# A change to a kernel

A Trainium2 kernel in raw Bass. Each change is traced through the code before it is run; then its result is given, and at the end why.

## The inputs

From the reference program:

~~~python
kernel_name = 'mk_decoder_postln_d2_seqx_r4_80c7e3'
~~~

The reference program's inputs, by name, type and shape:

~~~text
x: float32 [8, 256, 256]
ctx_1024: float32 [8, 120, 256]
L0_attn_kernel: float32 [3, 16, 256, 64]
L0_attn_WO: float32 [1, 1024, 256]
L0_xattn_Wq: float32 [256, 256]
L0_xattn_bq: float32 [256]
L0_xattn_Wk: float32 [256, 256]
L0_xattn_bk: float32 [256]
L0_xattn_Wv: float32 [256, 256]
L0_xattn_bv: float32 [256]
L0_xattn_Wo: float32 [256, 256]
L0_xattn_bo: float32 [256]
L0_ffn_w_gate: float32 [1024, 256]
L0_ffn_w_up: float32 [1024, 256]
L0_ffn_w_down: float32 [256, 1024]
L1_attn_ln1_g: float32 [256]
L1_attn_ln1_b: float32 [256]
L1_attn_ln2_g: float32 [256]
L1_attn_ln2_b: float32 [256]
L1_attn_Wq: float32 [256, 256]
L1_attn_bq: float32 [256]
L1_attn_Wk: float32 [256, 256]
L1_attn_bk: float32 [256]
L1_attn_Wv: float32 [256, 256]
L1_attn_bv: float32 [256]
L1_attn_Wi: float32 [256, 1]
L1_attn_bi: float32 [1]
L1_attn_Wf: float32 [256, 1]
L1_attn_bf: float32 [1]
L1_attn_Wo: float32 [256, 256]
L1_attn_bo: float32 [256]
L1_attn_W1: float32 [256, 768]
L1_attn_b1: float32 [768]
L1_attn_W2: float32 [768, 256]
L1_attn_b2: float32 [256]
L1_xattn_Wq: float32 [256, 256]
L1_xattn_bq: float32 [256]
L1_xattn_Wk1: float32 [256, 256]
L1_xattn_bk1: float32 [256]
L1_xattn_Wk2: float32 [256, 256]
L1_xattn_bk2: float32 [256]
L1_xattn_Wv1: float32 [256, 256]
L1_xattn_bv1: float32 [256]
L1_xattn_Wv2: float32 [256, 256]
L1_xattn_bv2: float32 [256]
L1_xattn_Wo: float32 [256, 256]
L1_xattn_bo: float32 [256]
L1_xattn_g0: float32 [256]
L1_xattn_beta0: float32 [256]
L1_xattn_g1: float32 [256]
L1_xattn_beta1: float32 [256]
L1_ffn_cn_w1: float32 [256, 256]
L1_ffn_cn_b1: float32 [256]
L1_ffn_cn_w2: float32 [256, 128]
L1_ffn_cn_b2: float32 [128]
L1_ffn_cn_w3: float32 [128, 64]
L1_ffn_cn_b3: float32 [64]
L1_ffn_cn_w4: float32 [64, 1]
L1_ffn_cn_b4: float32 [1]
L1_ffn_gc_w1: float32 [256, 128]
L1_ffn_gc_b1: float32 [128]
L1_ffn_gc_w2: float32 [128, 64]
L1_ffn_gc_b2: float32 [64]
L1_ffn_gc_w3: float32 [64, 1]
L1_ffn_gc_b3: float32 [1]
L1_ffn_adaptive_range: float32 [1]
~~~

## The kernel

This version passes the check below. Parts that the changes do not touch are left out, as marked.

~~~python
from contextlib import ExitStack
import concourse.bass as bass
from concourse import mybir
ALU = mybir.AluOpType
ACT = mybir.ActivationFunctionType
AX = mybir.AxisListType
F32 = mybir.dt.float32
BF16 = mybir.dt.bfloat16
P = 128
EPS = 1e-5
MAGIC = 12582912.0
COL_NAMES = ["L0_xattn_bq", "L0_xattn_bk", "L1_attn_ln1_g", "L1_attn_ln1_b", "L1_attn_ln2_g",
             "L1_attn_ln2_b", "L1_attn_b1", "L1_xattn_bq", "L1_xattn_bk1", "L1_xattn_bk2",
             "L1_xattn_g0", "L1_xattn_beta0", "L1_ffn_cn_b1", "L1_ffn_cn_b2", "L1_ffn_gc_b1"]
ROW_NAMES = ["L0_xattn_bv", "L0_xattn_bo", "L1_attn_bv", "L1_attn_bo", "L1_attn_b2",
# ... lines 16 to 18 left out
class Signal:
    def __init__(self, sem, per, before=0, stride=1):
        self.sem, self.per, self.before, self.stride = sem, per, before, stride
    def at(self, it, k):
        return it * self.per + self.before + self.stride * (k - 1) + 1
def first_pass(it):
    return isinstance(it, int) and it == 0
def decoder(nc, I, out):
    x = I["x"]
    B, S, D = x.shape
    M = I["ctxT"].shape[2]
    H, DH0 = I["L0_attn_kernel"].shape[1], I["L0_attn_kernel"].shape[3]
    DH = D // H
    KD = D // P
    NB = 2
    NI = B // NB
    T = NB * S // P
    TS = S // P
    N = NB * S
    J = H * DH0 // P
    HC = P // DH
    F0 = I["L0_ffn_w_gate"].shape[1]
    F1 = I["L1_attn_W1"].shape[1]
    C0, C1 = F0 // P, F1 // P
    G2 = I["L1_ffn_cn_w2"].shape[1]
    G3 = I["L1_ffn_cn_w3"].shape[1]
# ... lines 45 to 47 left out
    W0 = 1.0 / (DH0 * DH0 * H)
    with ExitStack() as es:
        def sb(name, shape, dt=F32):
            return es.enter_context(nc.sbuf_tensor(name, shape, dt))
        def signal(name, per=1):
            return Signal(es.enter_context(nc.semaphore(name)), per)
        def signals(name, steps, each=1):
            sem = es.enter_context(nc.semaphore(name))
            return {n: Signal(sem, each * len(steps), each * i) for i, n in enumerate(steps)}
        def signal_rounds(name, steps, rounds=1):
            sem = es.enter_context(nc.semaphore(name))
            return [Signal(sem, rounds * len(steps), i, len(steps)) for i in range(len(steps))]
        PS = es.enter_context(nc.psum_tensor("PS", [P, 8, 512], F32))
        def bank(n):
            return PS[:, n, :]
# ... lines 63 to 98 left out
        wq0 = sb("wq0", [P, KD, H * DH0])
        wk0 = sb("wk0", [P, KD, H * DH0])
        wv0 = sb("wv0", [P, KD, H * DH0])
# ... lines 102 to 120 left out
        cols = sb("cols", [P, I["cols"].shape[1]])
        col, first = {}, 0
        for n in COL_NAMES:
            width = I[n].shape[0] // P
# ... lines 125 to 128 left out
        rows = sb("rows", [P, len(ROW_NAMES), D])
        row = {n: rows[:, i, :] for i, n in enumerate(ROW_NAMES)}
# ... lines 131 to 149 left out
        turned_x = sb("turned_x", [P, KD, N])
        V, Q, K, E, R = 0, 4096, 8192, 12288, 16384
        work = sb("work", [P, R + 2240])
        v0 = view(work, V, P, [T, H * DH0])
# ... lines 154 to 164 left out
        vxp = sb("vxp", [M, NB, H // 2, 3, DH])
# ... lines 166 to 198 left out
        z_fi = sb("z_fi", [P, T, 2])
        za_fi = sb("za_fi", [P, T, 2])
        zl_fi = sb("zl_fi", [P, T, 2])
        log_fi = sb("log_fi", [P, T, 2])
        lf_wide = view(xh_room, 0, P, [T, P])
        bias_t = sb("bias_t", [P, T])
        decay = view(work, E + 1028, P, [NB, TS, S])
        den = sb("den", [P, T])
        dinv = sb("dinv", [P, T])
        gated = view(x5_room, 0, P, [T, D])
        mt = view(work, K, P, [C1, N])
        zm = view(xh_room, 0, P, [2, N])
        lm = view(x5_room, 0, P, [2, N])
        xr = view(work, K + 3072, P, [T, D])
        xb1 = xs["4"]
        q1 = view(x3_room, 0, P, [KD, N])
        k1m = [view(x1_room, 544 * i, P, [2, 2, M]) for i in range(2)]
        HP = HC // 2
        nmax1 = sb("nmax1", [M, 2, HP, 2])
        sum1 = sb("sum1", [M, 2, HP, 2])
        inv1 = sb("inv1", [M, 2, HP, 2])
        e1 = view(work, E, M, [2, HP, 2, S])
        v1p = sb("v1p", [M, 2, HP, 2, 2, DH])
        o1 = view(xh_room, 0, P, [KD, N])
        aff = gated
        norm_wide = {n: view(x1_room, 256 * i, P, [KD, P]) for i, n in enumerate(("L1_attn_ln1_b", "L1_xattn_beta0"))}
        FOLDED = ((m_w["Wv"], D, "L1_attn_ln1_g", "L1_attn_ln1_b", 0), (m_w["Wo"], D, "L1_attn_ln1_g", "L1_attn_ln1_b", 1),
                  (c_w["Wo"], D, "L1_xattn_g0", "L1_xattn_beta0", 4), (wfi, 2, "L1_attn_ln1_g", "L1_attn_ln1_b", 5))
        z1g = xs["z1"]
        z_now, z_twisted = view(work, E, P, [NB, KD, S]), view(work, E + 3072, P, [NB, KD, S])
        z_part = view(x1_room, 0, P, [NB, KD, S])
        x5_twisted = view(x2_room, 0, P, [T, D])
        h1 = view(work, E + 1024, P, [KD, N])
        h2 = view(work, E + 2048, P, [N])
        h3 = view(work, E + 2048 + N, G3, [N])
        tf = view(xh_room, 0, P, [NB, S])
        cpl = (view(xh_room, N, P, [NB, S]), view(work, R + 256, P, [NB, S]))
        mixed = view(work, R + 768, P, [NB, S])
        coef, cross_coef, out_coef = sb("coef", [P, T, 3]), sb("cross_coef", [P, T, 2]), sb("out_coef", [P, T, 2])
        n_w1m = sb("n_w1m", [P, D])
        sign = sb("sign", [P, 1])
        n_w4_wide = sb("n_w4_wide", [G3, P])
        gsum = sb("gsum", [P, KD, NB])
        gh1 = sb("gh1", [P, NB])
        gh2w = view(work, R, G3, [NB, P])
        gth = sb("gth", [P, NB])
        base = sb("base", [P, NB])
        wn = {"gate": view(late, 0, P, [KD, F0]), "up": view(late, 2048, P, [KD, F0]), "down": view(late, 4096, P, [C0, D])}
        x_in, xt_in = signal("x_in", 16), signal("xt_in", 16 * NB)
        ctx_in_s = signal("ctx_in", 16 * NB)
        got = {n: signal("got_" + n) for n in ("v0", "qk0", "o0", "x0", "ffn0", "ctx", "attn1", "x1", "ffn1",
                                               "cols", "rows")}
        out_sent = signal("out_sent", 16)
        filled = signal("filled")
        const_ready = signal("const_ready")
        zeroed = signal("zeroed")
        small_ready = signal("small_ready")
        w_summed = signal("w_summed")
        w_totalled = signal("w_totalled")
        w_scaled = signal("w_scaled")
        w_rounding = signal("w_rounding")
        w_rounded = signal("w_rounded")
        signs_done = signal("signs_done")
        TURNS = ("x1", "h", "m", "x4", "c0")
        turned, kept = signals("turned", TURNS, NB), signals("turn_kept", TURNS, NB)
        def signals_at(name, steps, each, places):
            sem = es.enter_context(nc.semaphore(name))
            return {n: Signal(sem, each, *places[n]) for n in steps}
        TAIL = {"z0": (10, 2), "z1": (11, 3), "5": (13, 2)}
        EARLY = {"1": (0, 1), "2": (2, 1), "3": (4, 1), "m": (6, 1), "4": (8, 1)}
        NORMS = {**EARLY, **TAIL, "out": (16, 1)}
        stats, aggr, var_ready, rstd_ready = (signals_at(n, NORMS, 18, NORMS) for n in ("stats", "aggr", "var_ready", "rstd_ready"))
        APPLIED = {**EARLY, "z0": (10, 1), "5": (12, 1), "out": (14, 1)}
        normed = signals_at("normed", APPLIED, 16, APPLIED)
        SUMS = {"1": (0, 1), "2": (2, 1), "3": (4, 1), "4": (6, 1), "z1": (8, 2), "5": (9, 2), "out": (12, 1)}
        summed = signals_at("summed", SUMS, 14, SUMS)
        v0_done, v0_kept = signal("v0_done", 2 * T), signal("v0_kept", 2 * T)
        q0_done, q0_kept = signal("q0_done", J), signal("q0_kept", J)
        k0_done, k0_kept = signal("k0_done", J), signal("k0_kept", J)
        U0 = J * NB
        s0_done, m0_done, p0_done = signal("s0_done", U0 * 2), signal("m0_done", U0 * 2), signal("p0_done", U0 * 2)
        i0_done, n0_done = signal("i0_done", U0), signal("n0_done", U0)
        t0_done = signal("t0_done", U0)
        t0_kept_v, t0_kept_a = signal("t0_kept_dve", U0), signal("t0_kept_act", U0)
        av0_done, o0_kept = signal("av0_done", U0), signal("o0_kept", J)
        y0_done = signal("y0_done", TS)
        kx_done, kx_kept, kxm_done = signal("kx_done"), signal("kx_kept"), signal("kxm_done", NB * KD)
        vx_done, vx_kept = signal("vx_done"), signal("vx_kept")
        k1_done, k1_kept, k1m_done = signal("k1_done", 2), signal("k1_kept", 2), signal("k1m_done", NB * KD)
        v1_done, v1_kept = signal("v1_done", 2), signal("v1_kept", 2)
        UX = NB * KD * TS
        qx_done, qx_kept = signal("qx_done", NB), signal("qx_kept", NB)
        sx_done, mx_done, dx_done, px_done = (signal(n, UX) for n in ("sx_done", "mx_done", "dx_done", "px_done"))
        tx_done, tx_kept = signal("tx_done", UX), signal("tx_kept", UX)
        avx_done, ix_done, ox_kept = (signal(n, NB * KD) for n in ("avx_done", "ix_done", "ox_kept"))
        xb_done, yx_done = signal("xb_done"), signal("yx_done", TS)
        a_max, a_clip, a_inv, a_scales, a_scale, a_tmp, a_q = signal_rounds(
# ... lines 296 to 313 left out
        den_done, dinv_done, gated_done = signal("den_done", T), signal("dinv_done", T), signal("gated_done", T)
        xm_done = signal("xm_done", T)
        z1_done, z1_kept, lm_done, mt_done = (signal(n, C1) for n in ("z1_done", "z1_kept", "lm_done", "mt_done"))
        xr_part, xr_done = signal("xr_part"), signal("xr_done")
        y4_done = signal("y4_done", TS)
        GX = NB * KD
        q1_done, q1_kept = signal("q1_done", NB), signal("q1_kept", NB)
        s1_done, m1_done, p1_done = (signal(n, GX * HC) for n in ("s1_done", "m1_done", "p1_done"))
        i1_done, v1p_done, av1_done = (signal(n, 2 * GX) for n in ("i1_done", "v1p_done", "av1_done"))
        o1_kept = signal("o1_kept", GX)
        o1_turned = signal("o1_turned", TS)
        z0g_done = signal("z0g_done", NB)
        y5_done, y5_biased = signal("y5_done", TS), signal("y5_biased", TS)
        x4b_done, z1g_done = signal("x4b_done"), signal("z1g_done", NB)
        folded = signal("folded")
        wide_ready, fold_scaled = signals_at("fold_pool", ("wide", "scaled"), 6, {"wide": (0, 1), "scaled": (2, 1)}).values()
        fold_done, fold_meaned = signals_at("fold_pe", ("done", "meaned"), 8, {"done": (0, 1), "meaned": (4, 1)}).values()
        x5_twist_done = signal("x5_twist_done", NB)
        CB = CYCLES * NB
        hh1_done, hh1x_done = signal("hh1_done", NB), signal("hh1x_done", NB)
        hh1_kept, hh2_done, hh2_kept, hh3_done, hh3_kept = (
            signal(n, CB) for n in ("hh1_kept", "hh2_done", "hh2_kept", "hh3_done", "hh3_kept"))
        tf_done, tf_tanh, cpl_done = (signal(n, CB) for n in ("tf_done", "tf_tanh", "cpl_done"))
        z_scaled, z_ready = signal("z_scaled", CB), signal("z_ready", CB - NB)
        z_freed = signal("z_freed", NB)
        mix_product, mix_plain, mix_ready = signal_rounds("mix_steps", ("product", "plain", "ready"), NB)
        coef_kept, coef_crossed, coef_ready, x5_scaled = signal_rounds("coef_steps", ("kept", "crossed", "ready", "x5 scaled"), NB)
        final_turned = signal("final_turned", NB)
        gg1_done, gg2_done, gg3_done = signal_rounds("gg_pe_steps", ("layer 1", "layer 2", "layer 3"), NB)
        gg1_kept, gg2_kept, gg3_tanh = signal_rounds("gg_act_steps", ("gelu 1", "gelu 2", "tanh"), NB)
        base_done = signal("base_done", NB)
        N_CONST = 13
        N_ZEROED = 1
        N_SMALL = 10
        N_COLS, N_ROWS = 3, 2
        blk = es.enter_context(nc.Block())
        def half_of(tile, g):
            return tile.rearrange("p h t (s e i) -> p (h t s) e i", e=2, i=64)[:, :, g, :]
        def by_tile(w, k):
            return w.rearrange("(k p) n -> p k n", k=k)
        def load_x(sp, it):
            if not first_pass(it):
                sp.wait_ge(normed["1"].sem, normed["1"].at(it - 1, NB))
            sp.dma_start(xa[:, :, :], x[it * NB:(it + 1) * NB].rearrange("b (t p) d -> p (b t) d", p=P)).then_inc(x_in.sem, 16)
        def load_turned_x(sp, it):
# ... lines 359 to 366 stand in the diff
            for b in range(NB):
                sp.dma_start(ctxt[:, :, b * M:(b + 1) * M], I["ctxT"][it * NB + b].rearrange("(k p) m -> p k m", p=P)
                             ).then_inc(ctx_in_s.sem, 16)
        def store(sp, it):
            sp.wait_ge(normed["out"].sem, normed["out"].at(it, NB))
# ... lines 372 to 383 stand in the diff
            for e in range(2):
                sp.dma_start(wo0[e * DH0:(e + 1) * DH0, :, :], wo[e]).then_inc(got["o0"].sem, 16)
            for n in xw_names:
                sp.dma_start(x0w[n][:, :, :], by_tile(I["L0_xattn_" + n], KD)).then_inc(got["x0"].sem, 16)
            for n, k in (("gate", KD), ("up", KD), ("down", C0)):
                sp.dma_start(wn[n][:, :, :], by_tile(I["L0_ffn_w_" + n], k)).then_inc(got["ffn0"].sem, 16)
            load_turned_x(sp, 1)
            sp.wait_ge(w_rounded.sem, 3)
            for n in ("Wk1", "Wk2", "Wv1", "Wv2"):
                sp.dma_start(c_w[n][:, :, :], by_tile(I["L1_xattn_" + n], KD)).then_inc(got["ctx"].sem, 16)
            for n in ("Wv", "Wo"):
                sp.dma_start(m_w[n][:, :, :], by_tile(I["L1_attn_" + n], KD)).then_inc(got["attn1"].sem, 16)
            sp.dma_start(w1[:, :, :], by_tile(I["L1_attn_W1"], KD)).then_inc(got["attn1"].sem, 16)
            sp.dma_start(w2[:, :, :], by_tile(I["L1_attn_W2"], C1)).then_inc(got["attn1"].sem, 16)
            for e, n in enumerate(("Wf", "Wi")):
                for k in range(KD):
                    sp.dma_start(wfi[:, k, e:e + 1], I["L1_attn_" + n][k * P:(k + 1) * P, :]).then_inc(got["attn1"].sem, 16)
            for n in ("Wq", "Wo"):
                sp.dma_start(c_w[n][:, :, :], by_tile(I["L1_xattn_" + n], KD)).then_inc(got["x1"].sem, 16)
            for t, n, k in ((n_w1, "cn_w1", KD), (n_w2, "cn_w2", KD), (g_w1, "gc_w1", KD)):
                sp.dma_start(t[:, :, :], by_tile(I["L1_ffn_" + n], k)).then_inc(got["ffn1"].sem, 16)
            for t, n in ((n_w3, "cn_w3"), (n_w4, "cn_w4"), (g_w2, "gc_w2"), (g_w3, "gc_w3")):
                sp.dma_start(t[:, :], I["L1_ffn_" + n]).then_inc(got["ffn1"].sem, 16)
            load_x(sp, 1)
            load_ctx(sp, 1)
            for it in range(1, NI - 1):
                load_turned_x(sp, it + 1)
                store(sp, it - 1)
# ... lines 412 to 419 stand in the diff
                for c in range(KD):
                    for ts in range(TS):
                        mm = pe.transpose(bank(TURN_BANK[name][b])[:, c * S + ts * P:c * S + (ts + 1) * P],
                                          src[:, TS * b + ts, c * P:(c + 1) * P], ident[:, :])
                mm.then_inc(turned[name].sem, 1)
            def turn_normed(it, name, src, b):
                pe.wait_ge(normed[{"x1": "1", "x4": "4"}.get(name, name)].sem, normed[{"x1": "1", "x4": "4"}.get(name, name)].at(it, b + 1))
                turn(it, name, src, b)
            def turn_sum3(it, b):
                pe.wait_ge(summed["3"].sem, summed["3"].at(it, b + 1))
                turn(it, "h", res, b)
            def project_columns(weight, b, n, src):
                for c in range(KD):
                    for k in range(KD):
                        mm = pe.matmul(bank(n)[:, c * S:(c + 1) * S], weight[:, k, c * P:(c + 1) * P],
                                       src[:, k, b * S:(b + 1) * S], start=(k == 0), stop=(k == KD - 1))
                return mm
            def project_batch(it, lhs, weight, kc, b, n):
                for t in range(TS * b, TS * b + TS):
                    mm = project_rows(it, lhs, weight, kc, D, t, n)
                return mm
            def project_rows(it, lhs, weight, kc, width, t, n):
                for k in range(kc):
                    mm = pe.matmul(bank(n)[:, (t % 2) * width:(t % 2 + 1) * width], lhs[:, k, t * P:(t + 1) * P],
                                   weight[:, k, :], start=(k == 0), stop=(k == kc - 1))
                return mm
            def total_weights():
                pe.wait_ge(w_summed.sem, 3)
                pe.matmul(bank(7)[:, 0:3], ones[:, :], w_sum[:, :], start=True, stop=True).then_inc(w_totalled.sem, 1)
            def values0(it, n):
                t, h = n // 2, n % 2
                if n == 0:
                    pe.wait_ge(xt_in.sem, xt_in.at(it, 16 * NB))
                    pe.wait_ge(vx_kept.sem, vx_kept.at(it - 1, 1))
                elif n > 1:
                    pe.wait_ge(v0_kept.sem, v0_kept.at(it, n))
                for k in range(KD):
                    mm = pe.matmul(bank(VALUE_FILL[n]), turned_x[:, k, t * P:(t + 1) * P],
                                   wv0[:, k, h * 512:(h + 1) * 512], start=(k == 0), stop=(k == KD - 1))
                mm.then_inc(v0_done.sem, 1)
            def queries0(it, j):
                if j == 0:
                    pe.wait_ge(v0_kept.sem, v0_kept.at(it, 2 * T))
                else:
                    pe.wait_ge(q0_kept.sem, q0_kept.at(it, j))
                for k in range(KD):
                    mm = pe.matmul(bank(7), wq0[:, k, j * P:(j + 1) * P], turned_x[:, k, :],
                                   start=(k == 0), stop=(k == KD - 1))
                mm.then_inc(q0_done.sem, 1)
            def keys0(it, j):
                if j == 0:
                    pe.wait_ge(q0_kept.sem, q0_kept.at(it, J))
                elif j == 4:
                    pe.wait_ge(p1_done.sem, p1_done.at(it - 1, GX * HC))
                elif j == 6:
                    pe.wait_ge(gg3_tanh.sem, gg3_tanh.at(it - 1, NB))
                elif j == 7:
                    pe.wait_ge(summed["out"].sem, summed["out"].at(it - 1, 1))
                else:
                    pe.wait_ge(k0_kept.sem, k0_kept.at(it, min(j, 4)))
                for k in range(KD):
                    mm = pe.matmul(bank(KEY_FILL[j]), wk0[:, k, j * P:(j + 1) * P], turned_x[:, k, :],
# ... lines 482 to 494 stand in the diff
                    mm.then_inc(v0_done.sem, 1)
                pe.wait_ge(got["qk0"].sem, 16 * 2 * KD)
                for j in range(J):
                    if j < 2:
                        pe.wait_ge(v0_kept.sem, 2 * T - 1 + j)
                    else:
                        pe.wait_ge(q0_kept.sem, j - 1)
                    for k in range(KD):
                        mm = pe.matmul(bank(7 - j % 2), wq0[:, k, j * P:(j + 1) * P], turned_x[:, k, :],
                                       start=(k == 0), stop=(k == KD - 1))
                    mm.then_inc(q0_done.sem, 1)
                for j in range(J):
                    if j < 2:
                        pe.wait_ge(q0_kept.sem, J - 1 + j)
                    else:
                        pe.wait_ge(k0_kept.sem, j - 1)
                    for k in range(KD):
                        mm = pe.matmul(bank(7 - j % 2), wk0[:, k, j * P:(j + 1) * P], turned_x[:, k, :],
                                       start=(k == 0), stop=(k == KD - 1))
                    mm.then_inc(k0_done.sem, 1)
            def scores0(it, u, last=None):
                j, b = u // NB, u % NB
                if u == 0:
                    pe.wait_ge(q0_kept.sem, q0_kept.at(it, J))
                    pe.wait_ge(k0_kept.sem, k0_kept.at(it, J - 2))
                elif u == 1:
                    if last is not None:
                        pe.wait_ge(tf_tanh.sem, tf_tanh.at(last, CB - 1))
                else:
                    pe.wait_ge(p0_done.sem, p0_done.at(it, 2 * (u - 1)))
                if u == NB * (J - 2):
                    pe.wait_ge(k0_kept.sem, k0_kept.at(it, J))
                for st in range(TS):
                    for hh in range(2):
                        rows = slice(hh * DH0, (hh + 1) * DH0)
                        mm = pe.matmul(bank(2 * (u % 2) + hh)[:, st * S:(st + 1) * S],
                                       q0[rows, j, b * S + st * P:b * S + (st + 1) * P],
                                       k0[rows, j, b, :], start=True, stop=True)
                        if st == TS - 1:
                            mm.then_inc(s0_done.sem, 1)
            def turn0(it, u):
                pe.wait_ge(n0_done.sem, n0_done.at(it, u + 1))
                if u == 0:
                    pe.wait_ge(k0_kept.sem, k0_kept.at(it, J - 1))
                if u > 0:
                    pe.wait_ge(t0_kept_v.sem, t0_kept_v.at(it, u))
                    pe.wait_ge(t0_kept_a.sem, t0_kept_a.at(it, u))
                for hh in range(2):
                    for tt in range(TS):
                        for st in range(TS):
                            for g in range(2):
                                rows, place = slice(64 * g, 64 * (g + 1)), 64 * ((hh * TS + tt) * TS + st)
                                mm = pe.transpose(bank(4 + g)[:, place:place + 64],
                                                  e0[rows, u % 2, st, hh, tt * P:(tt + 1) * P], ident[rows, rows])
                mm.then_inc(t0_done.sem, 1)
            def weigh0(it, u, last):
# ... lines 551 to 555 left out
                if u == 0:
                    pe.wait_ge(v0_kept.sem, v0_kept.at(it, 2 * T))
# ... lines 558 to 560 left out
                for tt in range(TS):
                    for hh in range(2):
                        mm = pe.matmul(bank(6)[hh * DH0:(hh + 1) * DH0, b * S:(b + 1) * S],
                                       v0[:, TS * b + tt, (2 * j + hh) * DH0:(2 * j + hh + 1) * DH0],
                                       e0t[:, u % 2, hh, tt, :], start=(tt == 0), stop=(tt == TS - 1))
                mm.then_inc(av0_done.sem, 1)
            def out0(it, t, lo, hi):
                if t == 0 and lo == 0:
                    if first_pass(it):
                        pe.wait_ge(got["o0"].sem, 16 * 2)
# ... lines 571 to 590 left out
            def context0_keys(it):
                pe.wait_ge(ctx_in_s.sem, ctx_in_s.at(it, 16 * NB))
                pe.wait_ge(k0_kept.sem, k0_kept.at(it, J))
                if first_pass(it):
                    pe.wait_ge(got["x0"].sem, 16 * len(xw_names))
# ... lines 596 to 599 left out
            def context1(it, kv):
                if first_pass(it) and kv == 0:
                    pe.wait_ge(got["ctx"].sem, 16 * 4)
# ... lines 603 to 614 left out
            def scores_x(it, n):
# ... lines 616 to 621 left out
                for g in range(2):
                    rows = slice(64 * g, 64 * (g + 1))
                    mm = pe.matmul(bank(SCORE_X[n % 2] + g)[:, 0:4 * M], qx[rows, c, b * S + st * P:b * S + (st + 1) * P],
                                   kxm[rows, n // 2 % 2, :, :], start=True, stop=True)
                mm.then_inc(sx_done.sem, 1)
            def turn_x(it, n):
# ... lines 628 to 632 left out
                for h in range(HC):
                    for g in range(2):
                        rows = slice(64 * g, 64 * (g + 1))
                        mm = pe.transpose(bank(4 + g)[0:M, h * 64:(h + 1) * 64], ex[rows, n % 2, h, :], ident[rows, rows])
                mm.then_inc(tx_done.sem, 1)
            def weigh_x(it, m, then=None):
                b, c = m // KD, m % KD
                pe.wait_ge(tx_kept.sem, tx_kept.at(it, 2 * m + 2))
                if m == 0:
                    pe.wait_ge(vx_kept.sem, vx_kept.at(it, 1))
                    if then is not None:
                        pe.wait_ge(v0_kept.sem, v0_kept.at(then, 2))
# ... lines 645 to 704 left out
            def fold_norms():
                pe.wait_ge(got["attn1"].sem, 16 * (4 + 2 * KD))
                pe.wait_ge(got["x1"].sem, 16 * 2)
# ... lines 708 to 767 left out
            def scores_1(it, n):
# ... lines 769 to 775 left out
                for kv in range(2):
                    for r in (n % HP, n % HP + 1):
                        rows = slice(32 * r, 32 * (r + 1))
                        mm = pe.matmul(bank(SCORE_1[r])[0:M, kv * S:(kv + 1) * S], k1m[g % 2][rows, kv, par, :],
                                       q1[rows, c, b * S:(b + 1) * S], start=True, stop=True)
# ... lines 781 to 840 left out
            def coupled_ffn(it, then=None):
                for step in STEPS:
                    for b, r in step:
                        if r == 0:
                            pe.wait_ge(normed["5"].sem, normed["5"].at(it, b + 1))
# ... lines 846 to 1010 left out
            def one_pass(it, last=None, then=None):
                attn0(it, last, then)
                cross0(it, then)
                ffn0(it, then)
                if first_pass(it):
                    fold_norms()
                    pe.wait_ge(folded.sem, len(FOLDED))
                    pe.wait_ge(got["ffn1"].sem, 16 * 7)
                    pe.wait_ge(small_ready.sem, N_SMALL)
                attn1(it, then)
                cross1(it, then)
                coupled_ffn(it, then)
            project_first()
            pe.wait_ge(const_ready.sem, N_CONST)
            pe.wait_ge(zeroed.sem, N_ZEROED)
            scores0(0, 0)
            one_pass(0, then=1)
            for it in range(1, NI - 1):
                one_pass(it, last=it - 1, then=it + 1)
            one_pass(NI - 1, last=NI - 2)
            turn_final(NI - 1, 1)
        @blk.scalar
        def _(act):
            def keep(it, name, b, scale=None, bias=None):
                n = TURN_BANK[name][b]
                act.wait_ge(turned[name].sem, turned[name].at(it, b + 1))
                if scale is None:
                    op = act.copy(turned_a[:, :, b * S:(b + 1) * S], bank(n).rearrange("p (c s) -> p c s", c=KD))
                else:
                    for c in range(KD):
                        op = act.activation(turned_a[:, c, b * S:(b + 1) * S], bank(n)[:, c * S:(c + 1) * S], ACT.Identity,
                                            scale=scale[:, c:c + 1], bias=bias[:, c:c + 1])
                op.then_inc(kept[name].sem, 1)
            def keep_queries(it, b, n, dst, bias, done, signal_kept):
                act.wait_ge(done.sem, done.at(it, b + 1))
                for c in range(KD):
                    op = act.activation(dst[:, c, b * S:(b + 1) * S], bank(n)[:, c * S:(c + 1) * S], ACT.Identity,
                                        bias=bias[:, c:c + 1])
                op.then_inc(signal_kept.sem, 1)
            def keep_v0(it, n):
                act.wait_ge(v0_done.sem, v0_done.at(it, n + 1))
                act.copy(v0[:, n // 2, n % 2 * 512:(n % 2 + 1) * 512], bank(VALUE_FILL[n])).then_inc(v0_kept.sem, 1)
            def keep_q0(it, j):
                act.wait_ge(q0_done.sem, q0_done.at(it, j + 1))
                act.mul(q0[:, j, :], bank(7), W0).then_inc(q0_kept.sem, 1)
            def keep_k0(it, j):
                act.wait_ge(k0_done.sem, k0_done.at(it, j + 1))
                act.copy(k0[:, j, :, :].rearrange("p b s -> p (b s)"), bank(KEY_FILL[j])).then_inc(k0_kept.sem, 1)
# ... lines 1059 to 1065 stand in the diff
                for j in range(J):
                    act.wait_ge(k0_done.sem, j + 1)
                    act.copy(k0[:, j, :, :].rearrange("p b s -> p (b s)"), bank(7 - j % 2)).then_inc(k0_kept.sem, 1)
            def exp0(it, u):
                for hh in range(2):
                    act.wait_ge(m0_done.sem, m0_done.at(it, 2 * u + hh + 1))
                    if u > 1:
                        act.wait_ge(t0_done.sem, t0_done.at(it, u - 1))
                    for st in range(TS):
                        op = act.activation(e0[:, u % 2, st, hh, :], bank(2 * (u % 2) + hh)[:, st * S:(st + 1) * S], ACT.Exp,
                                            bias=nmax0[:, u % 2, hh, st:st + 1], accum_out=sum0[:, u % 2, hh, st:st + 1])
                    op.then_inc(p0_done.sem, 1)
            def keep_e0t(it, u):
                act.wait_ge(t0_done.sem, t0_done.at(it, u + 1))
                act.copy(half_of(e0t[:, u % 2, :, :, :], 1), bank(5).rearrange("p (a i) -> p a i", i=64)).then_inc(t0_kept_a.sem, 1)
            def keep_o0(it, j):
                act.wait_ge(av0_done.sem, av0_done.at(it, NB * (j + 1)))
                act.copy(o0t[:, j, :], bank(6)).then_inc(o0_kept.sem, 1)
            def load_table(function):
                act.activation(table_probe[:, 0:1], minus_magic[:, 0:1], function, scale=0.0)
            def attn0(it, last=None):
                load_table(ACT.Exp)
                for u in range(U0 + 2):
                    if u < U0:
                        exp0(it, u)
                    if last is not None and u < 2:
                        keep_k0(it, J - 2 + u)
                    if u >= 2 and u % 2 == 1:
                        keep_o0(it, (u - 2) // 2)
                    if 1 <= u <= U0:
                        keep_e0t(it, u - 1)
            def cross0(it, then=None):
                def exp_x(n):
                    act.wait_ge(dx_done.sem, dx_done.at(it, n + 1))
                    act.activation(ex[:, n % 2, :, :], ex[:, n % 2, :, :], ACT.Exp).then_inc(px_done.sem, 1)
                keep(it, "x1", 0)
                if then is not None:
                    keep_v0(then, 0)
                keep_queries(it, 0, 4, qx, col["L0_xattn_bq"], qx_done, qx_kept)
                if then is not None:
                    keep_v0(then, 1)
                keep(it, "x1", 1)
                keep_queries(it, 1, 5, qx, col["L0_xattn_bq"], qx_done, qx_kept)
                exp_x(0)
                for n in range(UX):
# ... lines 1111 to 1116 left out
                    act.copy(ext[:, m % 2, :, n % 2 * P:(n % 2 + 1) * P].rearrange("p h (g s) -> p g h s", g=2),
# ... lines 1118 to 1124 left out
            def ffn0(it, then=None):
                def keep_quantized(b):
                    act.wait_ge(aq_turned.sem, aq_turned.at(it, b + 1))
                    act.copy(xqt[:, :, b * S:(b + 1) * S],
                             bank16(2)[:, b * KD * S:(b + 1) * KD * S].rearrange("p (c s) -> p c s", c=KD)
                             ).then_inc(aq_kept.sem, 1)
                def keep_hidden(t):
                    act.wait_ge(hq_turned.sem, hq_turned.at(it, t + 1))
                    act.copy(hqt[:, t % 2, :, :].rearrange("p c s -> p (c s)"), bank16(2)).then_inc(hq_kept.sem, 1)
# ... lines 1134 to 1264 left out
                        src = bank(HIDDEN[b])[:, c * S:(c + 1) * S] if r == 0 else z_now[:, b, c, :]
                        op = act.activation(h1[:, c, b * S:(b + 1) * S], src, ACT.Gelu,
                                            bias=col["L1_ffn_cn_b1"][:, c:c + 1])
                    op.then_inc(hh1_kept.sem, 1)
                def gelu_2(r, b):
                    act.wait_ge(hh2_done.sem, hh2_done.at(it, NB * r + b + 1))
                    act.activation(h2[:, b * S:(b + 1) * S], bank(3 + b)[:, 0:S], ACT.Gelu,
                                   bias=col["L1_ffn_cn_b2"][:, 0:1]).then_inc(hh2_kept.sem, 1)
                def gelu_3(r, b):
                    act.wait_ge(hh3_done.sem, hh3_done.at(it, NB * r + b + 1))
                    act.activation(h3[:, b * S:(b + 1) * S], bank(3 + b)[0:G3, S:2 * S], ACT.Gelu, bias=n_b3[:, 0:1]
                                   ).then_inc(hh3_kept.sem, 1)
                def tanh_4(r, b):
                    act.wait_ge(tf_done.sem, tf_done.at(it, NB * r + b + 1))
                    act.activation(tf[:, b, :], bank(3 + b)[:, 0:S], ACT.Tanh, scale=0.5, bias=half_b4[:, 0:1]
                                   ).then_inc(tf_tanh.sem, 1)
                def global_1(b):
                    act.wait_ge(gg1_done.sem, gg1_done.at(it, b + 1))
                    act.activation(gh1[:, b:b + 1], bank(5)[:, b:b + 1], ACT.Gelu, scale=1.0 / S, bias=col["L1_ffn_gc_b1"][:, 0:1]
                                   ).then_inc(gg1_kept.sem, 1)
                def global_2(b):
                    act.wait_ge(gg2_done.sem, gg2_done.at(it, b + 1))
                    act.activation(gh2w[:, b, :], bank(5)[0:G3, 2 + b:3 + b].to_broadcast([G3, P]), ACT.Gelu, bias=g_b2[:, 0:1]
                                   ).then_inc(gg2_kept.sem, 1)
                def global_3(b):
                    act.wait_ge(gg3_done.sem, gg3_done.at(it, b + 1))
                    act.activation(gth[:, b:b + 1], bank(5)[:, 4 + b:5 + b], ACT.Tanh, scale=0.5, bias=half_gb3[:, 0:1]
                                   ).then_inc(gg3_tanh.sem, 1)
                for step in STEPS:
                    for b, r in step:
                        if r == 0:
                            keep_c0(b)
                        gelu_1(r, b)
                        if r == 0:
                            global_1(b)
                    for b, r in step:
                        gelu_2(r, b)
                        if r == 0:
                            global_2(b)
                    for b, r in step:
                        gelu_3(r, b)
                        if r == 0:
                            global_3(b)
                    for b, r in step:
                        tanh_4(r, b)
# ... lines 1310 to 1316 stand in the diff
                cross0(it, then)
                ffn0(it, then)
                if first_pass(it):
                    act.wait_ge(small_ready.sem, N_SMALL)
                attn1(it, then)
                cross1(it, then)
                coupled_ffn(it, then)
            act.wait_ge(got["cols"].sem, 16 * N_COLS)
            keep_first()
            act.wait_ge(const_ready.sem, N_CONST)
            one_pass(0, then=1)
            for it in range(1, NI - 1):
                one_pass(it, last=it - 1, then=it + 1)
            one_pass(NI - 1, last=NI - 2)
        @blk.vector
        def _(dve):
            def norm_stats(it, name, src, b):
                for t in range(TS * b, TS * b + TS):
                    op = dve.bn_stats(stat[:, t, :], src(t))
                op.then_inc(stats[name].sem, 1)
                dve.wait_ge(stats[name].sem, stats[name].at(it, b + 1))
                dve.memset(dve_pause[:, b:b + 1], 0.0)
                for t in range(TS * b, TS * b + TS):
                    op = dve.bn_aggr(mv[:, t, :], stat[:, t, :])
                op.then_inc(aggr[name].sem, 1)
                dve.wait_ge(aggr[name].sem, aggr[name].at(it, b + 1))
                h = slice(TS * b, TS * b + TS)
                if name == "3":
                    dve.tensor_scalar(var_h[:, b, 0, :], mv[:, h, 1], 1.0 + EPS, EPS * EPS, ALU.mult, ALU.add)
                    dve.tensor_scalar(var_h[:, b, 1, :], mv[:, h, 1], EPS, None, ALU.add).then_inc(var_ready[name].sem, 1)
                else:
                    dve.tensor_scalar(var[:, h], mv[:, h, 1], EPS, None, ALU.add).then_inc(var_ready[name].sem, 1)
            def apply_norm(it, name, src, dst, b):
                dve.wait_ge(rstd_ready[name].sem, rstd_ready[name].at(it, b + 1))
                for t in range(TS * b, TS * b + TS):
                    op = dve.tensor_scalar(dst[:, t, :], src(t), mv[:, t, 0:1], rstd[:, t:t + 1], ALU.subtract, ALU.mult)
                op.then_inc(normed[name].sem, 1)
            def norm_summed(it, name, b):
                dve.wait_ge(summed[name].sem, summed[name].at(it, b + 1))
                norm_stats(it, name, of(res), b)
            def of(tile):
                return lambda t: tile[:, t, :]
            def halfbank(first, hf):
                return bank(first + hf).rearrange("p (t d) -> p t d", t=2)
            def tokens_of(n):
# ... lines 1362 to 1366 left out
            def sum_weight(i, n):
                if i == 0:
                    dve.wait_ge(got["ffn0"].sem, 16 * 3)
# ... lines 1370 to 1376 left out
            def round_weight(i, n, step):
# ... lines 1378 to 1381 left out
                elif step == 1:
# ... lines 1383 to 1451 left out
            def cross0(it):
                dve.wait_ge(x_in.sem, x_in.at(it, 16))
# ... lines 1454 to 1467 left out
                def quantize(hf):
                    h = slice(2 * hf, 2 * hf + 2)
                    dve.wait_ge(normed["2"].sem, normed["2"].at(it, hf + 1))
# ... lines 1471 to 1518 left out
                for t in range(T):
                    one = slice(t, t + 1)
# ... lines 1521 to 1541 left out
                if first_pass(it):
                    dve.wait_ge(got["ffn1"].sem, 16 * 7)
# ... lines 1544 to 1563 left out
                if not first_pass(it):
                    dve.wait_ge(out_sent.sem, out_sent.per * it)
            def attn1(it):
# ... lines 1567 to 1611 left out
                for t in range(T):
                    dve.wait_ge(normed["3"].sem, normed["3"].at(it, t // TS + 1))
# ... lines 1614 to 1647 left out
            def cross1(it):
# ... lines 1649 to 1676 left out
                def scale_z0(b):
# ... lines 1678 to 1682 left out
                    op.then_inc(normed["z0"].sem, 1)
                def sum_z1(b):
# ... lines 1685 to 1692 left out
                    dve.wait_ge(normed["z0"].sem, normed["z0"].at(it, b + 1))
# ... lines 1694 to 1783 left out
            def keep_coef(it, b):
                h = slice(TS * b, TS * b + TS)
# ... lines 1786 to 1788 left out
            def sum_out(it, b):
                h = slice(TS * b, TS * b + TS)
# ... lines 1791 to 1811 left out
            dve.wait_ge(got["cols"].sem, 16 * N_COLS)
            dve.wait_ge(got["rows"].sem, 16 * N_ROWS)
# ... lines 1814 to 1825 left out
            for it in range(1, NI - 1):
                one_pass(it, last=it - 1, then=it + 1)
            one_pass(NI - 1, last=NI - 2)
            apply_norm(NI - 1, "out", of(res), y, 0)
            keep_coef(NI - 1, 1)
            sum_out(NI - 1, 1)
            norm_summed(NI - 1, "out", 1)
            apply_norm(NI - 1, "out", of(res), y, 1)
        @blk.gpsimd
        def _(pool):
            def pause(k):
                pool.tensor_tensor(pool_pause[:, k % 2:k % 2 + 1], minus_half[:, 0:1], minus_half[:, 0:1], ALU.add)
            def rstd_of(it, name, b):
                h = slice(TS * b, TS * b + TS)
# ... lines 1840 to 1855 left out
            def layer0(it, last=None):
# ... lines 1857 to 1882 left out
                pool.wait_ge(normed["1"].sem, normed["1"].at(it, NB))
# ... lines 1884 to 1891 left out
                for b in range(NB):
# ... lines 1893 to 1900 left out
                    op.then_inc(normed["3"].sem, 1)
            def layer1(it):
# ... lines 1903 to 1929 left out
                for b in range(NB):
                    h = slice(TS * b, TS * b + TS)
                    pool.wait_ge(normed["5"].sem, normed["5"].at(it, b + 1))
# ... lines 1933 to 1979 left out
            for it in range(1, NI):
                layer0(it, last=it - 1)
                layer1(it)
            rstds_of(NI - 1, "out")
_INS = ["x", "ctx_1024", "L0_attn_kernel", "L0_attn_WO",
# ... lines 1985 to 1995 left out
def kernel(**inputs):
# ... lines 1997 to 2004 left out
    host["rows"] = _np.stack([host[n] for n in ROW_NAMES])
    host["scalars"] = _np.concatenate([host[n] for n in SCALAR_NAMES])
    host["xT"], host["ctxT"] = host["x"].transpose(0, 2, 1), host["ctx_1024"].transpose(0, 2, 1)
    for n in ("L0_xattn_Wq", "L0_xattn_Wk", "L0_xattn_Wv", "L0_xattn_Wo", "L0_ffn_w_gate", "L0_ffn_w_up", "L0_ffn_w_down"):
        host[n] = host[n].T
    for name in [n for n in _INS if n != "ctx_1024"] + ["cols", "rows", "scalars", "xT", "ctxT"]:
# ... lines 2011 to 2018 left out
~~~

## The check

Each version is built for the chip and then run in the instruction-level simulator with its race detector on. The run must end, and the outputs must be finite and agree with the reference within bounds. A version can fail by a data race, a semaphore race, a deadlock, NaN or inf, wrong values, a read of memory that it has not written, or a refusal by the build. The simulator fills memory that was never written with NaN and refuses most reads of bytes that still belong to an earlier tile.

## Change 1, to the kernel above

~~~diff
--- before.py
+++ after.py
@@ -359,8 +359,10 @@
             if not first_pass(it):
                 sp.wait_ge(k0_done.sem, k0_done.at(it - 1, J))
             for b in range(NB):
-                sp.dma_start(turned_x[:, :, b * S:(b + 1) * S], I["xT"][it * NB + b].rearrange("(k p) s -> p k s", p=P)
-                             ).then_inc(xt_in.sem, 16)
+                load_turned_half(sp, it, b)
+        def load_turned_half(sp, it, b):
+            sp.dma_start(turned_x[:, :, b * S:(b + 1) * S], I["xT"][it * NB + b].rearrange("(k p) s -> p k s", p=P)
+                         ).then_inc(xt_in.sem, 16)
         def load_ctx(sp, it):
             if not first_pass(it):
                 sp.wait_ge(k1_done.sem, k1_done.at(it - 1, 2))
@@ -372,12 +374,19 @@
             sp.dma_start(out[it * NB:(it + 1) * NB].rearrange("b (t p) d -> p (b t) d", p=P), y[:, :, :]).then_inc(out_sent.sem, 16)
         @blk.sync
         def _(sp):
-            load_turned_x(sp, 0)
-            for n, w in ((2, wv0), (0, wq0), (1, wk0)):
+            for half in range(2):
+                load_turned_half(sp, 0, half)
+                for k in range(KD):
+                    heads = slice(half * H // 2, (half + 1) * H // 2)
+                    sp.dma_start(wv0[:, k, half * 512:(half + 1) * 512].rearrange("p (h d) -> p h d", h=H // 2),
+                                 I["L0_attn_kernel"][2, heads, k * P:(k + 1) * P, :].rearrange("h p d -> p h d")
+                                 ).then_inc(got["v0"].sem, 16)
+            for n, w in ((0, wq0), (1, wk0)):
                 for k in range(KD):
                     sp.dma_start(w[:, k, :].rearrange("p (h d) -> p h d", h=H),
                                  I["L0_attn_kernel"][n, :, k * P:(k + 1) * P, :].rearrange("h p d -> p h d")
-                                 ).then_inc(got["v0" if n == 2 else "qk0"].sem, 16)
+                                 ).then_inc(got["qk0"].sem, 16)
+            sp.dma_start(rows[:, :, :], I["rows"].partition_broadcast(P)).then_inc(got["rows"].sem, 16)
             load_ctx(sp, 0)
             load_x(sp, 0)
             wo = I["L0_attn_WO"][0].rearrange("(d j e) m -> e d j m", j=J, e=2)
@@ -412,8 +421,11 @@
                 load_x(sp, it + 1)
                 load_ctx(sp, it + 1)
             store(sp, NI - 2)
-            store(sp, NI - 1)
-            sp.wait_ge(out_sent.sem, 16 * NI)
+            for b in range(NB):
+                sp.wait_ge(normed["out"].sem, normed["out"].at(NI - 1, b + 1))
+                sp.dma_start(out[(NI - 1) * NB + b].rearrange("(t p) d -> p t d", p=P), y[:, TS * b:TS * b + TS, :]
+                             ).then_inc(out_sent.sem, 16)
+            sp.wait_ge(out_sent.sem, 16 * (NI + 1))
         @blk.tensor
         def _(pe):
             def turn(it, name, src, b):
@@ -482,13 +494,14 @@
                                    start=(k == 0), stop=(k == KD - 1))
                 mm.then_inc(k0_done.sem, 1)
             def project_first():
-                pe.wait_ge(got["v0"].sem, 16 * KD)
                 for n in range(2 * T):
-                    if n == 0:
-                        pe.wait_ge(xt_in.sem, 16 * NB)
-                    elif n > 1:
+                    h, t = n // T, n % T
+                    if t == 0:
+                        pe.wait_ge(got["v0"].sem, 16 * KD * (h + 1))
+                    if n in (0, TS):
+                        pe.wait_ge(xt_in.sem, 16 * (1 + n // TS))
+                    if n > 1:
                         pe.wait_ge(v0_kept.sem, n - 1)
-                    t, h = n // 2, n % 2
                     for k in range(KD):
                         mm = pe.matmul(bank(7 - n % 2), turned_x[:, k, t * P:(t + 1) * P],
                                        wv0[:, k, h * 512:(h + 1) * 512], start=(k == 0), stop=(k == KD - 1))
@@ -1059,7 +1072,7 @@
             def keep_first():
                 for n in range(2 * T):
                     act.wait_ge(v0_done.sem, n + 1)
-                    act.copy(v0[:, n // 2, n % 2 * 512:(n % 2 + 1) * 512], bank(7 - n % 2)).then_inc(v0_kept.sem, 1)
+                    act.copy(v0[:, n % T, n // T * 512:(n // T + 1) * 512], bank(7 - n % 2)).then_inc(v0_kept.sem, 1)
                 for j in range(J):
                     act.wait_ge(q0_done.sem, j + 1)
                     act.mul(q0[:, j, :], bank(7 - j % 2), W0).then_inc(q0_kept.sem, 1)
@@ -1310,7 +1323,6 @@
             act.dma_start(cols[:, :], I["cols"]).then_inc(got["cols"].sem, 16)
             act.dma_start(n_b3[:, :], I["L1_ffn_cn_b3"].rearrange("(p c) -> p c", c=1)).then_inc(got["cols"].sem, 16)
             act.dma_start(g_b2[:, :], I["L1_ffn_gc_b2"].rearrange("(p c) -> p c", c=1)).then_inc(got["cols"].sem, 16)
-            act.dma_start(rows[:, :, :], I["rows"].partition_broadcast(P)).then_inc(got["rows"].sem, 16)
             act.dma_start(scalars[:, :], I["scalars"].partition_broadcast(P)).then_inc(got["rows"].sem, 16)
             def one_pass(it, last=None, then=None):
                 attn0(it, last)
~~~

### Trace

1. The hunks in order.
 - Hunk 1 splits `load_turned_x` into `load_turned_half`; it touches `turned_x` and `xt_in`.
 - Hunk 2 loads `turned_x` and `wv0` in interleaved halves on `xt_in` and `got["v0"]`, and moves the `rows` load to the sync queue.
 - Hunk 3 cuts the last store of `y` into two DMAs on `out_sent`, with a new final count.
 - Hunk 4 reorders `project_first` over half and token tile, with staged waits on `got["v0"]` and `xt_in`.
 - Hunk 5 changes the `v0` slices that `keep_first` writes.
 - Hunk 6 removes the `rows` load from the scalar queue.

2. Sizes. `turn` fills one bank with `c * S + ts * P`, and `keep` rearranges all 512 columns as `(c s)`, so KD * S = 512. `keep_v0` copies two 512-column halves, so H * DH0 = 1024 and J = 8. Moving operand `turned_x[:, k, :]` fills a bank, so N = NB * S = 512. With NB = 2 this gives S = 256, TS = 2, T = 4 and KD = 2.

3. Hunk 1. For `it >= 1` the wait `k0_done.at(it - 1, J)` still stands before both halves, and each adds 16 to `xt_in`. A pass adds 32, which matches `per = 16 * NB`. The helper is defined in the enclosing scope before any call runs, so the name resolves. Later passes are unchanged.

4. Hunk 2, shapes. For half 0, `heads` covers heads 0 to H/2, and the destination is `wv0[:, k, 0:512]` viewed as `h d` with H/2 heads. `half * H // 2` is 0, then H/2. Half 1 fills columns 512 to 1024. All of `wv0` is written, and two DMAs per half make 32 increments per half, 64 in all. The `qk0` count stays 16 * 2 * KD = 64.

5. Hunks 2 and 6, `rows`. The vector engine waits `got["rows"].sem, 16 * N_ROWS` = 32. One increment of 16 comes from `rows` on sync and one from `scalars` on scalar. 32 is the full total, so their completion order does not matter. No wait precedes the moved DMA on the sync queue, so nothing blocks it there.

6. Hunk 3. Earlier stores 0 to NI-2 give 16 * (NI - 1); the two halves add 32, which is 16 * (NI + 1). The first half waits `normed["out"].at(NI - 1, 1)` and reads `y[:, 0:2, :]`; the second waits for count 2 and reads `y[:, 2:4, :]`. The vector engine writes the halves by separate `apply_norm` calls on the last pass, the second while the first may be storing, but on disjoint tiles. The vector wait `out_sent.per * it` at the last pass is 16 * (NI - 1), and no half store can be issued before the norm that follows it. That count has only one set of increments that can meet it.

7. Hunks 4 and 5, PSUM and layout. n runs 0 to 7 with h = n // 4 and t = n % 4. n = 0 uses bank 7, n = 1 bank 6; n = 2 waits `v0_kept >= 1`, and n = 7 waits 6. The scalar engine copies bank `7 - n % 2` to `v0[:, n % T, n // T * 512:...]`. For n = 5 that is tile 1, columns 512 to 1024, which is the product of `turned_x` tile 1 and `wv0` half 1. The layout agrees with `keep_v0` of later passes. The query start waits `v0_kept >= 7` for bank 7 (n = 6) and 8 for bank 6 (n = 7), which match the new order as well.

8. Hunk 4, the first waits. What does `wait_ge(xt_in.sem, 16 * (1 + n // TS))` prove at n = 0? The value is 16. The sync engine issues, with no wait in between:
 - `turned_x` half 0, +16 on `xt_in`;
 - `wv0` half 0, k = 0 and 1, +32 on `got["v0"]`;
 - `turned_x` half 1, +16 on `xt_in`;
 - `wv0` half 1, k = 0 and 1, +32 on `got["v0"]`.

 Both `xt_in` DMAs can be in flight together. The Trainium skill's DMA page says that a completion increment of 16 is made of separate increments by the engines that finish independently, and that with two DMAs in flight on one semaphore a wait can pass before the earlier DMA has fully landed. Twelve increments of half 0 and four of half 1 already make 16.

9. Does another wait close this? Before the first matmul the tensor engine passes `wait_ge(got["v0"].sem, 32)` and `xt_in >= 16`. The former has the same form: 64 increments will arrive, from four DMAs without waits between them, and 32 can be reached from a mixture of half 0 and half 1. Neither proves half 0. Being issued on the same queue does not help, since that page states that completion is not FIFO per issuing engine.

10. What the removed code did: it waited for `16 * KD`, then the full total of `got["v0"]`, and for `16 * NB`, the full total of `xt_in` for that pass. A full total has only one way of being met. The printed first loads kept this form too: `got["qk0"].sem, 16 * 2 * KD` waits for both weights, even though queries need only `wq0`.

11. The later stages: at n = 2 the wait is `xt_in >= 32`, full for the first pass, and `load_turned_x(sp, 1)` comes only after `k0_done`, so it cannot add early. At n = 4 `got["v0"] >= 64` is full. The exposure is thus n = 0 and n = 1 for `turned_x` half 0, and it begins at n = 0 for `wv0` half 0 too.

12. Consequence on an unlucky schedule: the matmul at n = 0 reads bytes of `turned_x` or `wv0` that no completed DMA has written. In the simulator, whose timing may land the transfers in issue order, values could still be right; the race detector judges the ordering, and a partial wait that increments of two DMAs can meet is the defect it sees first. The same lack of proof is also an unordered write and read, so a data race is the second reading.

13. Weighing. Layout, banks, final counts and the moved `rows` load close. The two partial waits at n = 0, on `xt_in` and on `got["v0"]`, do not. They are met at the very start of the kernel, so a semaphore race is forecast as the first failure, with a pass only if the detector treats DMAs of one queue as completing in order.

Verdict before the run: it fails with a semaphore race (chance of passing: 17 in 100).

### Result

The version failed with a semaphore race.

~~~text
SemaphoreRace: PE (I-135) waits for semaphore $103 got_v0 >= 32, which can be met by SP (I-53) (incremented it to 16), SP (I-54) (incremented it to 32) and also by SP (I-56) (incremented it to 48), SP (I-57) (incremented it to 64): on hardware the wait may pass after either.
~~~

## Trying a fix

Step 9 already found this: PE's `got_v0 >= 32` needs I-53 and I-54, half 0, but I-56 and I-57, half 1, can supply counts. Step 8's `xt_in >= 16` shares the slip. Each stage needs a complete count; existing semaphores suffice, since later `ctx` loads follow `k0_done`.

~~~diff
--- before.py
+++ after.py
@@ -245,5 +245,5 @@
         base = sb("base", [P, NB])
         wn = {"gate": view(late, 0, P, [KD, F0]), "up": view(late, 2048, P, [KD, F0]), "down": view(late, 4096, P, [C0, D])}
-        x_in, xt_in = signal("x_in", 16), signal("xt_in", 16 * NB)
+        x_in, xt_in = signal("x_in", 16), Signal(es.enter_context(nc.semaphore("xt_in")), 16 * NB, -16)
         ctx_in_s = signal("ctx_in", 16 * NB)
         got = {n: signal("got_" + n) for n in ("v0", "qk0", "o0", "x0", "ffn0", "ctx", "attn1", "x1", "ffn1",
@@ -361,7 +361,7 @@
             for b in range(NB):
                 load_turned_half(sp, it, b)
-        def load_turned_half(sp, it, b):
+        def load_turned_half(sp, it, b, into=xt_in):
             sp.dma_start(turned_x[:, :, b * S:(b + 1) * S], I["xT"][it * NB + b].rearrange("(k p) s -> p k s", p=P)
-                         ).then_inc(xt_in.sem, 16)
+                         ).then_inc(into.sem, 16)
         def load_ctx(sp, it):
             if not first_pass(it):
@@ -376,10 +376,10 @@
         def _(sp):
             for half in range(2):
-                load_turned_half(sp, 0, half)
+                load_turned_half(sp, 0, half, (got["v0"], xt_in)[half])
                 for k in range(KD):
                     heads = slice(half * H // 2, (half + 1) * H // 2)
                     sp.dma_start(wv0[:, k, half * 512:(half + 1) * 512].rearrange("p (h d) -> p h d", h=H // 2),
                                  I["L0_attn_kernel"][2, heads, k * P:(k + 1) * P, :].rearrange("h p d -> p h d")
-                                 ).then_inc(got["v0"].sem, 16)
+                                 ).then_inc(got[("v0", "ctx")[half]].sem, 16)
             for n, w in ((0, wq0), (1, wk0)):
                 for k in range(KD):
@@ -497,8 +497,10 @@
                 for n in range(2 * T):
                     h, t = n // T, n % T
-                    if t == 0:
-                        pe.wait_ge(got["v0"].sem, 16 * KD * (h + 1))
-                    if n in (0, TS):
-                        pe.wait_ge(xt_in.sem, 16 * (1 + n // TS))
+                    if n == 0:
+                        pe.wait_ge(got["v0"].sem, 16 * (KD + 1))
+                    elif n == TS:
+                        pe.wait_ge(xt_in.sem, 16)
+                    elif n == T:
+                        pe.wait_ge(got["ctx"].sem, 16 * KD)
                     if n > 1:
                         pe.wait_ge(v0_kept.sem, n - 1)
@@ -613,5 +615,5 @@
             def context1(it, kv):
                 if first_pass(it) and kv == 0:
-                    pe.wait_ge(got["ctx"].sem, 16 * 4)
+                    pe.wait_ge(got["ctx"].sem, 16 * (4 + KD))
                 if kv > 0:
                     pe.wait_ge(k1_kept.sem, k1_kept.at(it, kv))
~~~

`got["v0"]` ends at 48, all for n = 0. `xt_in` stands at 16 after pass 0, then gains 32 per pass, matching `before = -16`. `got["ctx"]` has only 32 before `load_turned_x(sp, 1)` waits for all first keys, and 96 in total. No semaphore is added. A left-out wait on `got["ctx"]` with the old total of 64 is the main risk; the staged order survives, so a pass is likely. Chance of passing: 86 in 100.

The patched version passed the check.

The pass bears out that no staged wait can be met by a mixture of the two halves' loads any longer: n = 0 counts three DMAs, n = 2 `turned_x` half 1, n = 4 `wv0` half 1. The 32 on `got["ctx"]` at n = 4 is still only part of that semaphore's 96; it is safe because the four later loads are ordered after that wait. It was not run on a chip. The patch cures the fault and keeps the staging. It couples `got["ctx"]` to the first loads, so `context1` now counts 96. The `xt_in` hunks were not tested alone. The feared left-out wait on `got["ctx"]` did not show.

## Why change 1 failed

For a wait for at least a count that DMAs in flight are to bring, as here, an increment that it does not count is safe only if ordered after the wait or after the increments that it counts. The half-1 loads were neither. The message states the consequence, and the Trainium skill's DMA page gives the ground: completion is not FIFO per issuing engine. Before the change, full totals protected these lines. With the partial waits a chip could read stale `turned_x` or `wv0`; not run.

The trace in hindsight. The forecast was right. Step 9 decided it: "32 can be reached from a mixture of half 0 and half 1", on the semaphore the message names. Step 8 found the same form on `xt_in`, which the message leaves unnamed.

Steps 6 and 10 hold on a recount: NI - 1 earlier stores and two halves make 16 * (NI + 1), and `qk0` gets 2 * KD DMAs of 16, so 64 is full.

The result settles step 13's doubt: the detector does not treat DMAs of one queue as completing in order. The same form on `xt_in`, likely a second fault, is absent from the patched version.

To carry over. When a change replaces a wait for a semaphore's full total by staged partial waits, check whether DMAs of a later stage can add to that same semaphore before the wait has passed, without being ordered after the DMAs that it counts; if so, the partial count does not show that the earlier stage landed.
